# Moving six of the eight layer-norm applications from VectorE to ScalarE, with a GpSimd-computed shift and new engine orders

A Trainium2 kernel in raw Bass, reviewed for correctness before it was run.

## The reference

~~~python
import numpy as np
import jax
import jax.numpy as jnp
def _softmax(x, axis=-1):
    return jax.nn.softmax(x, axis=axis)
def _gelu(x):
    return jax.nn.gelu(x, approximate=True)
def _silu(x):
    return jax.nn.silu(x)
def _sigmoid(x):
    return jax.nn.sigmoid(x)
def _layernorm(x, axis=-1, eps=1e-05):
    m = jnp.mean(x, axis=axis, keepdims=True)
    v = jnp.var(x, axis=axis, keepdims=True)
    return (x - m) / jnp.sqrt(v + eps)
def _scatter_add(tgt, idx, src, axis=0):
    return tgt.at[idx].add(src)
def _segment_sum(src, seg, n):
    return jax.ops.segment_sum(src, seg, n)
kernel_name = 'mk_xattn_ffn_d1_seqx_r8_356559'
def setup_inputs(seed: int=0):
    np.random.seed(seed)
    _w = jnp.asarray
    def _rec_inputs():
        import jax
        import jax.numpy as jnp
        _rk = jax.random.key(seed)
        x = -0.000125 + 0.9999 * jax.random.normal(jax.random.fold_in(_rk, 1), (4, 256, 256), jnp.float32)
        _lenS = 256 - jax.random.randint(jax.random.fold_in(_rk, 7), (4,), 0, max(1, 256 // 4) + 1, jnp.int32)
        _lenS2 = 256 - jax.random.randint(jax.random.fold_in(_rk, 8), (4,), 0, max(1, 256 // 4) + 1, jnp.int32)
        _ctx_2048P = jax.random.normal(jax.random.fold_in(_rk, 11), (4, 16, 256), jnp.float32)
        _ctx_2048c = jax.random.dirichlet(jax.random.fold_in(_rk, 511), 0.3 * jnp.ones((16,), jnp.float32), (4, 256))
        _ctx_2048t = jnp.einsum('bsk,bkd->bsd', _ctx_2048c, _ctx_2048P)
        _ctx_2048t = _ctx_2048t * jax.lax.rsqrt(jnp.mean(jnp.square(_ctx_2048t)) + 1e-12) * 0.953939
        ctx_2048 = 4.13588e-05 + 0.999923 * (_ctx_2048t + 0.3 * jax.random.normal(jax.random.fold_in(_rk, 611), (4, 256, 256), jnp.float32))
        return (x, ctx_2048)
    x, ctx_2048 = _rec_inputs()
    def _L0_xattn_setup():
        import jax, jax.numpy as jnp
        import numpy as np
        D_MODEL = 256
        NUM_HEADS = 16
        HEAD_DIM = D_MODEL // NUM_HEADS
        key = jax.random.key(seed)
        ks = jax.random.split(key, 10)
        B, S, T = (4, 512, 128)
        s = 1.0 / np.sqrt(D_MODEL)
        inp = {'query': jax.random.normal(ks[0], (B, S, D_MODEL), jnp.float32), 'key_value': jax.random.normal(ks[1], (B, T, D_MODEL), jnp.float32), 'Wq': jax.random.normal(ks[2], (D_MODEL, D_MODEL), jnp.float32) * s, 'bq': jnp.zeros((D_MODEL,), jnp.float32), 'Wk': jax.random.normal(ks[3], (D_MODEL, D_MODEL), jnp.float32) * s, 'bk': jnp.zeros((D_MODEL,), jnp.float32), 'Wv': jax.random.normal(ks[4], (D_MODEL, D_MODEL), jnp.float32) * s, 'bv': jnp.zeros((D_MODEL,), jnp.float32), 'Wo': jax.random.normal(ks[5], (D_MODEL, D_MODEL), jnp.float32) * s, 'bo': jnp.zeros((D_MODEL,), jnp.float32)}
        return inp
    _L0_xattn_all = _L0_xattn_setup()
    _L0_xattn_in = {k: v for k, v in _L0_xattn_all.items() if k in ('Wq', 'bq', 'Wk', 'bk', 'Wv', 'bv', 'Wo', 'bo')}
    del _L0_xattn_all
    def _L0_ffn_setup():
        import jax, jax.numpy as jnp
        import numpy as np
        B, S, H = (4, 256, 256)
        E = 8
        F = H // E
        TOPK = 2
        LORA_R = 16
        LORA_SCALE = 1.0
        key = jax.random.key(seed)
        ks = jax.random.split(key, 7)
        x = jax.random.normal(ks[0], (B, S, H), dtype=jnp.float32)
        G = jax.random.normal(ks[1], (H, E), dtype=jnp.float32)
        gate_w = jax.random.normal(ks[2], (E, F, H), dtype=jnp.float32) * np.float32(np.sqrt(2.0 / H))
        up_w = jax.random.normal(ks[3], (E, F, H), dtype=jnp.float32) * np.float32(np.sqrt(2.0 / H))
        down_w = jax.random.normal(ks[4], (E, H, F), dtype=jnp.float32) * np.float32(np.sqrt(2.0 / F))
        lora_A = jax.random.normal(ks[5], (E, LORA_R, H), dtype=jnp.float32) * np.float32(np.sqrt(2.0 / H))
        lora_B = jax.random.normal(ks[6], (E, H, LORA_R), dtype=jnp.float32) * np.float32(np.sqrt(2.0 / LORA_R))
        return {'x': x, 'G': G, 'gate_w': gate_w, 'up_w': up_w, 'down_w': down_w, 'lora_A': lora_A, 'lora_B': lora_B}
    _L0_ffn_all = _L0_ffn_setup()
    _L0_ffn_in = {k: v for k, v in _L0_ffn_all.items() if k in ('G', 'gate_w', 'up_w', 'down_w', 'lora_A', 'lora_B')}
    del _L0_ffn_all
    return {'x': x, 'ctx_2048': ctx_2048, 'L0_xattn_Wq': _L0_xattn_in['Wq'], 'L0_xattn_bq': _L0_xattn_in['bq'], 'L0_xattn_Wk': _L0_xattn_in['Wk'], 'L0_xattn_bk': _L0_xattn_in['bk'], 'L0_xattn_Wv': _L0_xattn_in['Wv'], 'L0_xattn_bv': _L0_xattn_in['bv'], 'L0_xattn_Wo': _L0_xattn_in['Wo'], 'L0_xattn_bo': _L0_xattn_in['bo'], 'L0_ffn_G': _L0_ffn_in['G'], 'L0_ffn_gate_w': _L0_ffn_in['gate_w'], 'L0_ffn_up_w': _L0_ffn_in['up_w'], 'L0_ffn_down_w': _L0_ffn_in['down_w'], 'L0_ffn_lora_A': _L0_ffn_in['lora_A'], 'L0_ffn_lora_B': _L0_ffn_in['lora_B']}
def reference(x, ctx_2048, L0_xattn_Wq, L0_xattn_bq, L0_xattn_Wk, L0_xattn_bk, L0_xattn_Wv, L0_xattn_bv, L0_xattn_Wo, L0_xattn_bo, L0_ffn_G, L0_ffn_gate_w, L0_ffn_up_w, L0_ffn_down_w, L0_ffn_lora_A, L0_ffn_lora_B):
    import jax
    import jax.numpy as jnp
    def _L0_xattn_ref(query, key_value, Wq, bq, Wk, bk, Wv, bv, Wo, bo):
        import jax, jax.numpy as jnp
        import numpy as np
        D_MODEL = 256
        NUM_HEADS = 16
        HEAD_DIM = D_MODEL // NUM_HEADS
        B, S, _ = query.shape
        T = key_value.shape[1]
        Q = query @ Wq.T + bq
        K = key_value @ Wk.T + bk
        V = key_value @ Wv.T + bv
        Q = Q.reshape(B, S, NUM_HEADS, HEAD_DIM).transpose(0, 2, 1, 3)
        K = K.reshape(B, T, NUM_HEADS, HEAD_DIM).transpose(0, 2, 1, 3)
        V = V.reshape(B, T, NUM_HEADS, HEAD_DIM).transpose(0, 2, 1, 3)
        scale = 1.0 / np.sqrt(HEAD_DIM).astype(np.float32)
        scores = jnp.einsum('bhsd,bhtd->bhst', Q, K) * scale
        attn = jax.nn.softmax(scores, axis=-1)
        ctx = jnp.einsum('bhst,bhtd->bhsd', attn, V)
        ctx = ctx.transpose(0, 2, 1, 3).reshape(B, S, D_MODEL)
        return ctx @ Wo.T + bo
    def _L0_ffn_ref(x, G, gate_w, up_w, down_w, lora_A, lora_B):
        import jax, jax.numpy as jnp
        import numpy as np
        B, S, H = (4, 256, 256)
        E = 8
        F = H // E
        TOPK = 2
        LORA_R = 16
        LORA_SCALE = 1.0
        scores = jax.nn.softmax(jnp.einsum('bsh,he->bse', x, G), axis=-1)
        value, indices = jax.lax.top_k(scores, TOPK)
        onehot = jax.nn.one_hot(indices, E, dtype=value.dtype)
        w = jnp.einsum('bsk,bske->bse', value, onehot)
        gate = jax.nn.silu(jnp.einsum('bsh,efh->bsef', x, gate_w))
        up = jnp.einsum('bsh,efh->bsef', x, up_w)
        gated = gate * up
        out = jnp.einsum('bsef,bse,ehf->bsh', gated, w, down_w)
        lr = jnp.einsum('bsh,erh->bser', x, lora_A)
        out = out + LORA_SCALE * jnp.einsum('bser,bse,ehr->bsh', lr, w, lora_B)
        return out
    x = x + _L0_xattn_ref(_layernorm(x, axis=-1), ctx_2048, L0_xattn_Wq, L0_xattn_bq, L0_xattn_Wk, L0_xattn_bk, L0_xattn_Wv, L0_xattn_bv, L0_xattn_Wo, L0_xattn_bo)
    x = x + _L0_ffn_ref(_layernorm(x, axis=-1), L0_ffn_G, L0_ffn_gate_w, L0_ffn_up_w, L0_ffn_down_w, L0_ffn_lora_A, L0_ffn_lora_B)
    return x
_drawn_inputs = setup_inputs
def setup_inputs(seed=0):
    import zlib
    import numpy as np
    out = dict(_drawn_inputs(seed))
    spreads = {'L0_xattn_bq': (0.0, 0.1),
     'L0_xattn_bk': (0.0, 0.1),
     'L0_xattn_bv': (0.0, 0.1),
     'L0_xattn_bo': (0.0, 0.1)}
    factors = {}
    for name, (base, spread) in spreads.items():
        noise = np.random.default_rng([zlib.crc32(name.encode()), seed]).standard_normal(out[name].shape)
        drawn = base * np.exp(spread * noise) if base else spread * noise
        out[name] = jnp.asarray(drawn.astype(out[name].dtype))
    for name, factor in factors.items():
        out[name] = (out[name] * factor).astype(out[name].dtype)
    return out
~~~

## The kernel before

This version passed the check below.

Parts that the change does not touch are left out, as marked.

~~~python
from contextlib import ExitStack
import concourse.bass as bass
from concourse import mybir
F32 = mybir.dt.float32
F32R = mybir.dt.float32r
ALU = mybir.AluOpType
ACT = mybir.ActivationFunctionType
AX = mybir.AxisListType
P = 128
B, S, T, D = 4, 256, 256, 256
HEADS = 16
HD = D // HEADS
PAIRS = HEADS // 2
E, F, R = 8, 32, 16
EF, ER = E * F, E * R
KT = D // P
ST = S // P
TT = T // P
QUAD = 32
GROUPS = HEADS // 4
BLK = S // QUAD
EPS = 1e-5
SCALE = HD ** -0.5
NSTACK = 3
NWARM = 6
NPROB = 8
NWORK = 3
ROWS = 3 * QUAD
MROW = ROWS + HEADS
WORK_STAGES = {"xT", "k", "q", "v", "mrow", "o", "x2T", "low", "glu0", "glu1", "hT", "lT", "down"}
ON_POOL = {("xT", 2), ("xT", 3), ("k", 2), ("k", 3), ("q", 2), ("q", 3), ("x2T", 0), ("x2T", 1), ("x2T", 2),
           ("weigh", 0), ("weigh", 1), ("weigh", 2)}
ORDERS = {
    "tensor": """
        xT:0 k:0 q:0 k:1 xT:1 q:1 v:0 v:1 max:0.0-5 xT:2 max:0.6-10 bias:0 max:0.11-12 q:2
        max:0.13-14 k:2 max:0.15 max:1.0 xT:3 max:1.1 mrow:0 max:1.2-3 attn:0.0-1 max:1.4 attn:0.2
        max:1.5 attn:0.3 max:1.6 k:3 max:1.7-8 attn:0.4 pv:0.0 attn:0.5-6 max:1.9-10 q:3 max:1.11
        attn:0.7 max:1.12 attn:0.8-9 max:1.13-14 pv:0.1 max:1.15 attn:0.10-11 max:2.0 mrow:1 max:2.1
        attn:0.12-13 max:2.2 v:2 max:2.3 attn:0.14 max:2.4 attn:0.15 pv:0.2 attn:1.0-1 max:2.5-6
        pv:0.3 max:2.7 attn:1.2 max:2.8 attn:1.3-4 max:2.9-10 attn:1.5 pv:1.0 attn:1.6-7 max:2.11-12
        attn:1.8-9 max:2.13 o:0 attn:1.10 max:2.14-15 attn:1.11 pv:1.1 attn:1.12-13 v:3 max:3.0-1
        mrow:2 pv:1.2 attn:1.14 max:3.2-3 attn:1.15 x2T:0 max:3.4 attn:2.0 max:3.5 attn:2.1-2
        max:3.6-7 attn:2.3 pv:1.3 max:3.8 attn:2.4 max:3.9 attn:2.5 low:0 max:3.10 attn:2.6 max:3.11
        attn:2.7 o:1 max:3.12 attn:2.8 max:3.13 pv:2.0 max:3.14 attn:2.9 max:3.15 glu0:0 attn:2.10
        mrow:3 attn:2.11 pv:2.1 attn:2.12-13 glu1:0 attn:2.14-15 pv:2.2 attn:3.0-1 x2T:1 attn:3.2-3
        pv:2.3 attn:3.4-5 pv:3.0 attn:3.6-7 o:2 attn:3.8-9 pv:3.1 attn:3.10 lT:0 low:1 attn:3.11-12
        glu0:1 attn:3.13-14 pv:3.2 hT:0 attn:3.15 glu1:1 x2T:2 pv:3.3 down:0 o:3 lT:1 low:2 hT:1
        glu0:2 glu1:2 down:1 x2T:3 hT:2 lT:2 low:3 glu0:3 glu1:3 down:2 hT:3 lT:3 down:3
    """,
    "vector": """
        ln1:0 ctx:0 norm1:0 wk:0 ctx:1 xT:0 wq:0 ln1:1 k:0 norm1:1 q:0 xT:1 ln1:2 ln1:3 wv:0 norm1:2
        k:1 ctx:2 q:1 max:0.0-12 norm1:3 max:0.13-14 bias:0 max:0.15 max:1.0-8 pv:0.0 max:1.9-15
        max:2.0-2 pv:0.1 max:2.3-4 pv:0.2 max:2.5-8 pv:0.3 max:2.9-13 pv:1.0 o:0 max:2.14 ln2:0
        max:2.15 pv:1.1 max:3.0-1 norm2:0 max:3.2-5 pv:1.2 max:3.6-9 pv:1.3 route1:0 max:3.10-11
        route2:0 max:3.12-15 pv:2.0 o:1 ln2:1 pv:2.1 glu0:0 norm2:1 pv:2.2 route3:0 glu1:0 pv:2.3
        pv:3.0 o:2 ln2:2 pv:3.1 route1:1 norm2:2 route2:1 glu0:1 pv:3.2 route3:1 glu1:1 pv:3.3
        down:0 o:3 ln2:3 route1:2 route2:2 norm2:3 route3:2 glu0:2 glu1:2 down:1 x2T:3 route1:3
        route2:3 glu0:3 route3:3 glu1:3 weigh:3 down:2 down:3
    """,
    "scalar": """
        wk:0 wq:0 xT:0 k:0 wv:0 q:0 xT:1 wf:0 k:1 qload:0 q:1 qload:0.1 v:0 v:1 xT:2 q:2 k:2 mrow:0
        attn:0.0-3 xT:3 attn:0.4-6 k:3 attn:0.7-9 q:3 attn:0.10-13 mrow:1 attn:0.14-15 attn:1.0 v:2
        attn:1.1-13 mrow:2 attn:1.14-15 v:3 attn:2.0-1 x2T:0 attn:2.2-5 low:0 attn:2.6-10 exps:0
        attn:2.11-13 glu0:0 mrow:3 attn:2.14-15 attn:3.0-1 glu1:0 attn:3.2-7 x2T:1 attn:3.8-10 low:1
        attn:3.11 exps:1 attn:3.12 lT:0 attn:3.13 glu0:1 attn:3.14-15 glu1:1 hT:0 x2T:2 lT:1 low:2
        exps:2 hT:1 glu0:2 glu1:2 x2T:3 hT:2 low:3 lT:2 glu0:3 exps:3 glu1:3 hT:3 lT:3
    """,
    "gpsimd": """
        ln1:0 zeros:0 ln1:1 minus:0 ln1:2 zeros:1 ln1:3 ctx:3 zeros:2 xT:2 consts:0 q:2 k:2 ones:0
        xT:3 q:3 xo:0 k:3 xo:1 ln2:0 x2T:0 ln2:1 xo:2 xo:3 weigh:0 x2T:1 ln2:2 weigh:1 x2T:2 ln2:3
        weigh:2
    """,
    "sync": """
        wf:0 xload:2 ctx:2 ctx:3 xload:3 k:0 q:0 kload:0 q:1 loads:0 k:1 minus:1 qload:1 kload:1 q:2
        mrow:0 minus:2 k:2 qload:2 kload:2 mrow:1 k:3 q:3 kload:3 qload:3 mrow:2 mrow:3 down:0
        down:1 down:2 down:3
    """,
}
def plan(engine):
    stages = []
    for word in ORDERS[engine].split():
        name, _, at = word.partition(":")
        item, _, steps = at.partition(".")
        first, _, last = (steps or "0").partition("-")
        stages += [(name, int(item), i) for i in range(int(first), int(last or first) + 1)]
    return stages
def xattn_moe_kernel(nc, x, ctxT, wattn, wffn, woT, wdown, loraB, bq, bk, bv, bo, out):
    WORK, used = {}, 0
    for name, b, _ in plan("tensor"):
        if name in WORK_STAGES:
            WORK[name, b] = (used % NWORK, used // NWORK)
            used += 1
    WEIGHTS = {name: (n, slice(n * D, (n + 1) * D)) for n, name in enumerate(("wk", "wq", "wv"))}
    with ExitStack() as ctx:
        def sb(name, shape, dt=F32):
            return ctx.enter_context(nc.sbuf_tensor(name, shape, dt))
        def sem(name):
            return ctx.enter_context(nc.semaphore(name))
        s_bank = [ctx.enter_context(nc.psum_tensor(f"s_bank{i}", [P, ST, T], F32)) for i in range(2)]
        t_bank = [ctx.enter_context(nc.psum_tensor(f"t_bank{i}", [P, TT, S], F32)) for i in range(2)]
        u_bank = ctx.enter_context(nc.psum_tensor("u_bank", [P, 2, S], F32))
        work = [ctx.enter_context(nc.psum_tensor(f"work{i}", [P, 2, S], F32)) for i in range(NWORK)]
        WA, WF = 3 * D, 2 * EF + ER + E
        wa_hi, wa_lo = sb("wa_hi", [P, KT, WA], F32R), sb("wa_lo", [P, KT, WA], F32R)
        wf_hi, wf_lo = sb("wf_hi", [P, KT, WF], F32R), sb("wf_lo", [P, KT, WF], F32R)
        wo = sb("wo", [P, KT, D])
        wd = sb("wd", [P, EF // P, D])
        lb = sb("lb", [P, D])
        bq_sb, bk_sb = sb("bq_sb", [P, KT]), sb("bk_sb", [P, KT])
        bv_sb, bo_sb = sb("bv_sb", [P, KT]), sb("bo_sb", [P, D])
        ident = sb("ident", [P, P])
        earlier = sb("earlier", [P, E, E])
        mhalf = sb("mhalf", [P, ST])
        xs = sb("xs", [P, B, ST, D])
        xo = sb("xo", [P, 2, ST, D])
        cT = sb("cT", [P, 2, KT, T])
        cT_hi, cT_lo = sb("cT_hi", [P, 2, KT, T], F32R), sb("cT_lo", [P, 2, KT, T], F32R)
        stats = sb("stats", [P, 2, B, ST, 6])
        mv = sb("mv", [P, 2, B, ST, 2])
        vare = sb("vare", [P, 2, B, ST])
        rstd = sb("rstd", [P, 2, B, ST])
        xn = sb("xn", [P, 2, ST, D])
        xT_hi, xT_lo = sb("xT_hi", [P, 2, KT, S], F32R), sb("xT_lo", [P, 2, KT, S], F32R)
        k_hi, k_lo = sb("k_hi", [P, KT, T], F32R), sb("k_lo", [P, KT, T], F32R)
        q_hi, q_lo = sb("q_hi", [P, KT, S], F32R), sb("q_lo", [P, KT, S], F32R)
        vaug = sb("vaug", [P, 3, TT, HEADS, QUAD])
        kstack = [sb(f"kstack{i}", [P, HEADS, T], F32R) for i in range(NSTACK)]
        qstack = [sb(f"qstack{i}", [P, PAIRS, S], F32R) for i in range(NSTACK)]
        rowmax = sb("rowmax", [P, 2, ST, HEADS])
        probs = sb("probs", [P, NPROB, TT, S])
        flat_probs = probs[:].rearrange("p n t s -> p (n t s)")
        wa = flat_probs[:, 0:KT * WA].rearrange("p (k o) -> p k o", k=KT)
        wf = flat_probs[:, KT * WA:KT * (WA + WF)].rearrange("p (k o) -> p k o", k=KT)
        uT = sb("uT", [P, GROUPS, BLK, QUAD])
        rden = sb("rden", [P, GROUPS, BLK])
        un = sb("un", [P, 2, BLK, 2, HD])
        attnT = sb("attnT", [P, 2, S])
        x2 = xs
        whole = {name: sb(f"{name}_whole", [P, 2, S]) for name in ("xT", "x2T", "k", "q")}
        low = sb("low", [P, ST, ER + E])
        top = sb("top", [P, ST])
        below, ex, rank = sb("below", [P, ST, E]), sb("ex", [P, ST, E]), sb("rank", [P, ST, E])
        ahead, tied = sb("ahead", [P, ST, E, E]), sb("tied", [P, ST, E, E])
        esum, einv = sb("esum", [P, ST]), sb("einv", [P, ST])
        wexp = sb("wexp", [P, ST, E])
        th = sb("th", [P, ST, EF])
        hid = sb("hid", [P, ST, EF])
        hidT = sb("hidT", [P, EF // P, S])
        lw = sb("lw", [P, ST, ER])
        lT = sb("lT", [P, S])
        res = sb("res", [P, 2, ST, D])
        k_parts = nc.dram_tensor("k_parts", [2, 2, D, T], F32, kind="Internal").ap()
        q_parts = nc.dram_tensor("q_parts", [2, 2, D, S], F32, kind="Internal").ap()
        x_in = [sem(f"x_in{b}") for b in range(B)]
        c_in = [sem(f"c_in{b}") for b in range(B)]
        wk_in, wq_in, wv_in, wf_in = sem("wk_in"), sem("wq_in"), sem("wv_in"), sem("wf_in")
        bias_in, value_bias_in = sem("bias_in"), sem("value_bias_in")
        wo_in, wd_in = sem("wo_in"), sem("wd_in")
        consts, earlier_ready = sem("consts"), sem("earlier_ready")
        kzero, khalf = sem("kzero"), sem("khalf")
        kminus = [sem(f"kminus{i}") for i in range(NSTACK)]
        vones = sem("vones")
        wa_hi_ready, wa_lo_ready = sem("wa_hi_ready"), sem("wa_lo_ready")
        wf_hi_ready, wf_ready = sem("wf_hi_ready"), sem("wf_ready")
        work_ready = [sem(f"work_ready{i}") for i in range(NWORK)]
        work_free = [sem(f"work_free{i}") for i in range(NWORK)]
        moments = [sem(f"moments{w}") for w in (1, 2)]
        rstd_ready = [sem(f"rstd_ready{w}") for w in (1, 2)]
        xn_ready = [sem(f"xn_ready{w}") for w in (1, 2)]
        dve_chain = sem("dve_chain")
        pool_chain = sem("pool_chain")
        hi_ready = [sem(f"hi_ready{w}") for w in (1, 2)]
        c_ready = sem("c_ready")
        khi_ready, qhi_ready = sem("khi_ready"), sem("qhi_ready")
        k_stored, q_stored = sem("k_stored"), sem("q_stored")
        k_stacked = [sem(f"k_stacked{i}") for i in range(NSTACK)]
        q_stacked = [sem(f"q_stacked{i}") for i in range(NSTACK)]
        pool_parts = {name: sem(f"{name}_parts") for name in ("xT", "x2T", "k", "q")}
        q_late = sem("q_late")
        s_ready, max_done = sem("s_ready"), sem("max_done")
        mrow_ready = [sem(f"mrow_ready{b}") for b in range(B)]
        t_ready, exp_done = sem("t_ready"), sem("exp_done")
        pv_done, u_read = sem("pv_done"), sem("u_read")
        attn_ready = sem("attn_ready")
        bias_product, bias_ready = sem("bias_product"), sem("bias_ready")
        xo_ready = sem("xo_ready")
        below_ready, e_ready = sem("below_ready"), sem("e_ready")
        th_ready = sem("th_ready")
        weights_ready, weighed = sem("weights_ready"), sem("weighed")
        stored = [sem(f"stored{b}") for b in range(B)]
        def pooled(name, b):
            return sum((name, n) in ON_POOL for n in range(b + 1))
        def wait_parts(engine, name, b):
            if (name, b) in ON_POOL:
                engine.wait_ge(pool_parts[name], pooled(name, b))
            else:
                bank, turn = WORK[name, b]
                engine.wait_ge(work_free[bank], turn + 1)
        def weigh(engine, b):
            engine.wait_ge(weights_ready, b + 1)
            for st in ("glu0", "glu1"):
                gb, gt = WORK[st, b]
                engine.wait_ge(work_free[gb], gt + 1)
            for t in range(ST):
                units = hid[:, t].rearrange("p (e f) -> p e f", e=E)
                ins = engine.tensor_tensor(units, units, wexp[:, t].unsqueeze(2).to_broadcast([P, E, F]), ALU.mult)
            ins.then_inc(weighed, 1)
            if b:
                tb, tt = WORK["lT", b - 1]
                engine.wait_ge(work_ready[tb], tt + 1)
            for t in range(ST):
                ins = engine.tensor_tensor(lw[:, t].rearrange("p (e r) -> p e r", e=E),
                                           low[:, t, 0:ER].rearrange("p (e r) -> p e r", e=E),
                                           wexp[:, t].unsqueeze(2).to_broadcast([P, E, R]), ALU.mult)
            ins.then_inc(weighed, 1)
        def wait_context(engine, b):
            engine.wait_ge(c_in[b], 16)
            if b >= 2:
                for reader in ("k", "v"):
                    bank, turn = WORK[reader, b - 2]
                    engine.wait_ge(work_ready[bank], turn + 1)
        def query_stack(engine, b, half):
            engine.wait_ge(q_stored, 32 * (b + 1))
# ... lines 224 to 226 left out
            for g, part in enumerate((0, 1, 0)):
                engine.dma_start(qstack[b % NSTACK][QUAD * g:QUAD * (g + 1), pairs].bitcast(F32),
                                 q_parts[b % 2, part].rearrange("(p r) s -> r p s", r=QUAD)[:, pairs])\
                    .then_inc(q_late if half else q_stacked[b % NSTACK], 16)
        block = ctx.enter_context(nc.Block())
        @block.sync
        def _(sp):
            wview = wattn.rearrange("(k p) o -> p k o", p=P)
            sp.dma_start(xs[:, 0], x[0].rearrange("(t p) d -> p t d", p=P)).then_inc(x_in[0], 16)
            sp.dma_start(wa[:, :, 0:D], wview[:, :, 0:D]).then_inc(wk_in, 16)
            sp.dma_start(wa[:, :, D:2 * D], wview[:, :, D:2 * D]).then_inc(wq_in, 16)
            sp.dma_start(cT[:, 1], ctxT[1].rearrange("(k p) t -> p k t", p=P)).then_inc(c_in[1], 16)
            sp.dma_start(wa[:, :, 2 * D:3 * D], wview[:, :, 2 * D:3 * D]).then_inc(wv_in, 16)
            sp.dma_start(xs[:, 1], x[1].rearrange("(t p) d -> p t d", p=P)).then_inc(x_in[1], 16)
            sp.dma_start(bv_sb[:], bv).then_inc(value_bias_in, 16)
            sp.dma_start(bo_sb[:], bo.partition_broadcast(P)).then_inc(value_bias_in, 16)
# ... lines 243 to 246 left out
            for name, b, i in plan("sync"):
# ... lines 248 to 281 left out
                if name == "xload":
                    sp.dma_start(xs[:, b], x[b].rearrange("(t p) d -> p t d", p=P)).then_inc(x_in[b], 16)
                if name == "wf":
                    sp.dma_start(wf, wffn.rearrange("(k p) o -> p k o", p=P)).then_inc(wf_in, 16)
                if name == "loads":
                    output_loads()
                if name == "minus":
                    sp.wait_ge(kminus[0], 1)
                    sp.wait_ge(kzero, b + 1)
                    sp.dma_start(kstack[b][ROWS:MROW].bitcast(F32), kstack[0][ROWS:MROW].bitcast(F32)).then_inc(kminus[b], 16)
                if name == "mrow":
                    bank, turn = WORK["mrow", b]
                    sp.wait_ge(work_free[bank], turn + 1)
                    rows = qstack[b % NSTACK][ROWS:MROW].bitcast(F32)
                    sp.dma_start(rows[:, 2:PAIRS], rows[:, 0:1].to_broadcast([HEADS, PAIRS - 2, S]))\
                        .then_inc(mrow_ready[b], 16)
                if name == "down":
                    bank, turn = WORK["down", b]
                    sp.wait_ge(work_free[bank], turn + 1)
                    sp.dma_start(out[b].rearrange("(t p) d -> p t d", p=P), res[:, b % 2]).then_inc(stored[b], 16)
# ... lines 302 to 304 left out
        def _(pool):
            chain = [0]
            def link(ins):
                chain[0] += 1
                ins.then_inc(pool_chain, 1)
                pool.wait_ge(pool_chain, chain[0])
            pool.memset(mhalf[:], -0.5).then_inc(consts, 1)
            link(pool.memset(ident[:], 0.0))
            pool.affine_select(out=ident[:], in_=ident[:], compare_op=ALU.not_equal, fill=1.0, base=0,
                               pattern=[[-1, P]], channel_multiplier=1).then_inc(consts, 1)
# ... lines 315 to 318 left out
                    z = z[:, HEADS // 2:]
                pool.memset(z, 0.0).then_inc(kzero, 1)
                pool.wait_ge(kzero, i + 1)
            def own_rows():
                pool.wait_ge(khalf, 1)
                rows = kstack[0][ROWS:MROW]
                pool.affine_select(out=rows, in_=rows, compare_op=ALU.not_equal, fill=-1.0, base=0,
                                   pattern=[[-1, HEADS], [0, T]], channel_multiplier=1).then_inc(kminus[0], 1)
                pool.wait_ge(kminus[0], 1)
            def other_constants():
                link(pool.memset(earlier[:], 1.0))
                pool.affine_select(out=earlier[:], in_=earlier[:], compare_op=ALU.is_ge, fill=0.0, base=-1,
                                   pattern=[[1, E], [-1, E]], channel_multiplier=0).then_inc(earlier_ready, 1)
                pool.wait_ge(earlier_ready, 1)
                pool.wait_ge(wf_hi_ready, 1)
                pool.tensor_tensor(wf_lo[:], wf, wf_hi[:].bitcast(F32), ALU.subtract).then_inc(wf_ready, 1)
                pool.wait_ge(wf_ready, 1)
            for name, b, i in plan("gpsimd"):
                if name in ("ln1", "ln2"):
                    w = int(name == "ln2")
                    pool.wait_ge(moments[w], b + 1)
                    link(pool.tensor_scalar(vare[:, w, b], mv[:, w, b, :, 1], EPS, None, ALU.add))
                    pool.tensor_tensor(rstd[:, w, b], vare[:, w, b], mhalf[:], ALU.pow).then_inc(rstd_ready[w], 1)
                    pool.wait_ge(rstd_ready[w], b + 1)
                if name in ("xT", "x2T", "k", "q"):
                    hi, lo = {"xT": (xT_hi[:, 0], xT_lo[:, 0]), "x2T": (xT_hi[:, 1], xT_lo[:, 1]),
                              "k": (k_hi[:], k_lo[:]), "q": (q_hi[:], q_lo[:])}[name]
                    bank, turn = WORK[name, b]
                    pool.wait_ge(work_free[bank], turn + 1)
                    if name in ("k", "q"):
                        pool.wait_ge(k_stored if name == "k" else q_stored, 32 * b)
                    pool.tensor_tensor(lo, whole[name][:], hi.bitcast(F32), ALU.subtract).then_inc(pool_parts[name], 1)
                    pool.wait_ge(pool_parts[name], pooled(name, b))
                if name == "weigh":
                    weigh(pool, b)
                    pool.wait_ge(weighed, 2 * b + 2)
                if name == "ctx":
                    wait_context(pool, b)
                    pool.wait_ge(c_ready, b)
                    link(pool.tensor_scalar(cT_hi[:, b % 2], cT[:, b % 2], 1.0, None, ALU.mult))
                    pool.tensor_tensor(cT_lo[:, b % 2], cT[:, b % 2], cT_hi[:, b % 2].bitcast(F32), ALU.subtract)\
                        .then_inc(c_ready, 1)
                    pool.wait_ge(c_ready, b + 1)
                if name == "minus":
                    own_rows()
                if name == "zeros":
                    zero_stack(b)
                if name == "ones":
                    for n in range(3):
# ... lines 368 to 371 left out
                if name == "xo":
                    pool.wait_ge(bias_ready, 1)
                    if b >= 2:
                        pool.wait_ge(moments[1], b - 1)
                    for t in range(ST):
                        pool.tensor_tensor(xo[:, b % 2, t], xs[:, b, t], bo_sb[:], ALU.add).then_inc(xo_ready, 1)
                    pool.wait_ge(xo_ready, ST * (b + 1))
        @block.scalar
        def _(act):
            act.dma_start(cT[:, 0], ctxT[0].rearrange("(k p) t -> p k t", p=P)).then_inc(c_in[0], 16)
            act.dma_start(bk_sb[:], bk).then_inc(bias_in, 16)
            act.dma_start(bq_sb[:], bq).then_inc(bias_in, 16)
            for name, b, i in plan("scalar"):
                if (name, b) in WORK:
                    bank, turn = WORK[name, b]
                if name in WEIGHTS:
                    n, at = WEIGHTS[name]
                    act.wait_ge((wk_in, wq_in, wv_in)[n], 16)
                    act.copy(wa_hi[:, :, at], wa[:, :, at]).then_inc(wa_hi_ready, 1)
                if name == "qload":
                    query_stack(act, b, i)
                if name == "wf":
                    act.wait_ge(wf_in, 16)
                    act.copy(wf_hi[:], wf).then_inc(wf_hi_ready, 1)
                if name in ("xT", "x2T"):
                    w = int(name == "x2T")
                    act.wait_ge(work_ready[bank], turn + 1)
                    if (name, b) in ON_POOL:
                        if pooled(name, b) > 1:
                            act.wait_ge(pool_parts[name], pooled(name, b) - 1)
                    act.copy(xT_hi[:, w], work[bank][:]).then_inc(hi_ready[w], 1)
                    if (name, b) in ON_POOL:
                        act.copy(whole[name][:], work[bank][:]).then_inc(work_free[bank], 1)
                if name in ("k", "q"):
                    dst, bias, done, kept = (k_hi, bk_sb, khi_ready, k_stored) if name == "k" else (q_hi, bq_sb, qhi_ready, q_stored)
                    act.wait_ge(work_ready[bank], turn + 1)
                    act.wait_ge(bias_in, 32)
                    if b:
                        act.wait_ge(kept, 32 * b)
                    if pooled(name, b) > 1:
                        act.wait_ge(pool_parts[name], pooled(name, b) - 1)
                    for o in range(KT):
                        ins = act.activation(dst[:, o], work[bank][:, o], ACT.Identity, bias=bias[:, o:o + 1])
                    ins.then_inc(done, 1)
                    if (name, b) in ON_POOL:
                        for o in range(KT):
                            ins = act.activation(whole[name][:, o], work[bank][:, o], ACT.Identity, bias=bias[:, o:o + 1])
                        ins.then_inc(work_free[bank], 1)
                if name == "v":
                    act.wait_ge(work_ready[bank], turn + 1)
                    if b >= 3:
                        act.wait_ge(pv_done, GROUPS * (b - 2))
                    act.copy(vaug[:, b % 3, :, :, 0:HD], work[bank][:].rearrange("p t (h d) -> p t h d", d=HD))\
                        .then_inc(work_free[bank], 1)
                if name == "mrow":
                    act.wait_ge(work_ready[bank], turn + 1)
                    act.copy(qstack[b % NSTACK][ROWS:MROW, 0:2], work[bank][0:HEADS, 0:1].to_broadcast([HEADS, 2, S])).then_inc(work_free[bank], 1)
                if name == "attn":
                    n = HEADS * b + i
                    act.wait_ge(t_ready, n + 1)
# ... lines 432 to 434 left out
                    if n >= NPROB:
                        act.wait_ge(pv_done, (n - NPROB) // 4 + 1)
                    act.activation(probs[:, n % NPROB], t_bank[n % 2][:], ACT.Exp, scale=SCALE).then_inc(exp_done, 1)
                if name == "low":
                    act.wait_ge(work_ready[bank], turn + 1)
                    if b:
                        act.wait_ge(weighed, 2 * b)
                    act.copy(low[:], work[bank][:, :, D - ER - E:D]).then_inc(work_free[bank], 1)
                if name == "exps":
                    act.wait_ge(below_ready, b + 1)
                    act.activation(ex[:], below[:], ACT.Exp).then_inc(e_ready, 1)
                if name in ("glu0", "glu1"):
                    act.wait_ge(work_ready[bank], turn + 1)
                    act.activation(th[:, int(name[3])], work[bank][:, 0], ACT.Tanh, scale=0.5).then_inc(th_ready, 1)
                if name in ("hT", "lT"):
                    act.wait_ge(work_ready[bank], turn + 1)
                    if b:
                        db, dt = WORK["down", b - 1]
                        act.wait_ge(work_ready[db], dt + 1)
                    if name == "hT":
                        act.copy(hidT[:], work[bank][:]).then_inc(work_free[bank], 1)
                    else:
                        act.copy(lT[:], work[bank][:, 0]).then_inc(work_free[bank], 1)
        @block.vector
        def _(dve):
            chain = [0]
            def link(ins):
                chain[0] += 1
                ins.then_inc(dve_chain, 1)
# ... lines 464 to 474 left out
            for name, b, i in plan("vector"):
# ... lines 476 to 490 left out
                if name in ("norm1", "norm2"):
# ... lines 492 to 494 left out
                    if b:
                        tb, tt = WORK["x2T" if w else "xT", b - 1]
                        dve.wait_ge(work_ready[tb], tt + 1)
                    for t in range(ST):
                        ins = dve.tensor_scalar(xn[:, w, t], src[:, t], mv[:, w, b, t, 0:1], rstd[:, w, b, t:t + 1],
                                                ALU.subtract, ALU.mult)
                    ins.then_inc(xn_ready[w], 1)
                if name in ("xT", "x2T"):
                    w = int(name == "x2T")
# ... lines 504 to 520 left out
                if name == "max":
                    n = HEADS * b + i
                    dve.wait_ge(s_ready, n + 1)
                    dve.tensor_reduce(rowmax[:, b % 2, :, i], s_bank[n % 2][:], AX.X, ALU.max).then_inc(max_done, 1)
                if name == "pv":
                    n = GROUPS * b + i
# ... lines 527 to 532 left out
                    if i % 2:
                        link(ins)
                        if b and i == 1:
                            ob, ot = WORK["o", b - 1]
                            dve.wait_ge(work_ready[ob], ot + 1)
                        dve.transpose(attnT[:, i // 2], un[:, i // 2]).then_inc(attn_ready, 1)
                if name == "o":
                    dve.wait_ge(work_ready[bank], turn + 1)
                    dve.wait_ge(xo_ready, ST * (b + 1))
                    ins = dve.tensor_tensor(x2[:, b], work[bank][:], xo[:, b % 2], ALU.add)
# ... lines 543 to 566 left out
                if name == "route3":
# ... lines 568 to 572 left out
                    link(dve.scalar_tensor_tensor(out=ex[:], in0=rank[:], scalar=1.5, in1=ex[:], op0=ALU.is_lt,
                                                  op1=ALU.mult))
                    dve.tensor_tensor(wexp[:], ex[:], wide(einv[:]), ALU.mult).then_inc(weights_ready, 1)
                if name in ("glu0", "glu1"):
                    t = int(name[3])
                    dve.wait_ge(th_ready, ST * b + t + 1)
                    if b and t == 0:
                        tb, tt = WORK["hT", b - 1]
                        dve.wait_ge(work_ready[tb], tt + 1)
                    link(dve.scalar_tensor_tensor(out=hid[:, t], in0=th[:, t], scalar=1.0, in1=work[bank][:, 0],
                                                  op0=ALU.add, op1=ALU.mult))
                    dve.scalar_tensor_tensor(out=hid[:, t], in0=work[bank][:, 1], scalar=0.5, in1=hid[:, t],
                                             op0=ALU.mult, op1=ALU.mult).then_inc(work_free[bank], 1)
                if name == "weigh":
                    weigh(dve, b)
                if name == "down":
                    dve.wait_ge(work_ready[bank], turn + 1)
                    if b >= 2:
                        dve.wait_ge(stored[b - 2], 16)
                    dve.tensor_tensor(res[:, b % 2], work[bank][:], x2[:, b], ALU.add).then_inc(work_free[bank], 1)
        @block.tensor
        def _(pe):
# ... lines 595 to 605 left out
            for name, b, i in plan("tensor"):
# ... lines 607 to 611 left out
                if name in ("xT", "x2T"):
                    w = int(name == "x2T")
                    pe.wait_ge(xn_ready[w], b + 1)
                    for k in range(KT):
                        for t in range(ST):
                            ins = pe.transpose(dst[:, k, t * P:(t + 1) * P], xn[:, w, t, k * P:(k + 1) * P], ident[:])
                    ins.then_inc(work_ready[bank], 1)
                if name == "k":
                    pe.wait_ge(wa_lo_ready, 1)
                    pe.wait_ge(c_ready, b + 1)
                    for o in range(KT):
                        ins = product(dst[:, o], lambda i, k: wap[i][:, k, o * P:(o + 1) * P], lambda j, k: cp[j][:, b % 2, k])
                    ins.then_inc(work_ready[bank], 1)
                if name == "q":
                    pe.wait_ge(wa_lo_ready, 2)
                    wait_parts(pe, "xT", b)
                    for o in range(KT):
                        ins = product(dst[:, o], lambda i, k: wap[i][:, k, D + o * P:D + (o + 1) * P],
                                      lambda j, k: xp[j][:, 0, k])
                    ins.then_inc(work_ready[bank], 1)
                if name == "v":
                    pe.wait_ge(wa_lo_ready, 3)
                    pe.wait_ge(c_ready, b + 1)
                    for t in range(TT):
                        ins = product(dst[:, t], lambda i, k: cp[i][:, b % 2, k, t * P:(t + 1) * P],
                                      lambda j, k: wap[j][:, k, 2 * D:3 * D])
                    ins.then_inc(work_ready[bank], 1)
                if name == "bias":
                    pe.wait_ge(wo_in, 16)
# ... lines 641 to 661 left out
                if name == "mrow":
                    pe.wait_ge(max_done, HEADS * (b + 1))
                    for t in range(ST):
                        ins = pe.transpose(dst[0:HEADS, 0, t * P:(t + 1) * P], rowmax[:, b % 2, t], ident[:])
                    ins.then_inc(work_ready[bank], 1)
                if name == "attn":
                    n = HEADS * b + i
                    if n >= 2:
                        pe.wait_ge(exp_done, n - 1)
                    if i == 0:
                        mb, mt = WORK["mrow", b]
                        pe.wait_ge(work_free[mb], mt + 1)
                        if b < NSTACK:
                            pe.wait_ge(kminus[b], 16 if b else 1)
                    elif i == 4:
                        pe.wait_ge(mrow_ready[b], 16)
# ... lines 678 to 699 left out
                if name == "o":
                    pe.wait_ge(wo_in, 16)
                    pe.wait_ge(attn_ready, 2 * (b + 1))
                    for t in range(ST):
                        for k in range(2):
                            ins = pe.matmul(dst[:, t], attnT[:, k, t * P:(t + 1) * P], wo[:, k], start=(k == 0),
                                            stop=(k == 1))
                    ins.then_inc(work_ready[bank], 1)
                if name in ("low", "glu0", "glu1"):
                    if name == "low":
                        pe.wait_ge(wf_ready, 1)
                        wait_parts(pe, "x2T", b)
                        for t in range(ST):
                            ins = product(dst[:, t], lambda i, k: xp[i][:, 1, k, t * P:(t + 1) * P],
                                          lambda j, k: wfp[j][:, k, WF - D:WF])
                    else:
                        t = int(name[3])
                        ins = product(dst[:].rearrange("p o f -> p (o f)"),
                                      lambda i, k: xp[i][:, 1, k, t * P:(t + 1) * P],
                                      lambda j, k: wfp[j][:, k, 0:2 * EF])
                    ins.then_inc(work_ready[bank], 1)
                if name == "hT":
                    pe.wait_ge(weighed, 2 * b + 1)
                    for k in range(EF // P):
                        for t in range(ST):
                            ins = pe.transpose(dst[:, k, t * P:(t + 1) * P], hid[:, t, k * P:(k + 1) * P], ident[:])
                    ins.then_inc(work_ready[bank], 1)
                if name == "lT":
                    pe.wait_ge(weighed, 2 * b + 2)
                    for t in range(ST):
                        ins = pe.transpose(dst[:, 0, t * P:(t + 1) * P], lw[:, t], ident[:])
                    ins.then_inc(work_ready[bank], 1)
                if name == "down":
                    if b == 0:
# ... lines 734 to 737 left out
                    for t in range(ST):
# ... lines 739 to 741 left out
                        ins = pe.matmul(dst[:, t], lT[:, at], lb[:], start=False, stop=True)
                    ins.then_inc(work_ready[bank], 1)
def kernel(**inputs):
    import numpy as np
# ... lines 746 to 764 left out
    for name, v in arrays.items():
        arrays[name] = v = np.ascontiguousarray(v)
        args.append(nc.dram_tensor(name, v.shape, mybir.dt.from_np(v.dtype), kind="ExternalInput").ap())
    args.append(nc.dram_tensor("out", [B, S, D], F32, kind="ExternalOutput").ap())
# ... lines 769 to 772 left out
~~~

## The change

VectorE is the busiest engine, so the change moves the normalisation of `norm1:1-3` and `norm2:0-2` onto ScalarE. GpSimd already computes `rstd`. It now also forms `shift = -mean * rstd`, so that ScalarE can write `xn` as one `Identity` activation per row tile with per-partition scale and bias. The `vector` and `scalar` orders are rewritten to match, and a new semaphore pair `shift_ready` carries the handoff.

~~~diff
--- before.py
+++ after.py
@@ -29,8 +29,9 @@
 MROW = ROWS + HEADS
 WORK_STAGES = {"xT", "k", "q", "v", "mrow", "o", "x2T", "low", "glu0", "glu1", "hT", "lT", "down"}
 ON_POOL = {("xT", 2), ("xT", 3), ("k", 2), ("k", 3), ("q", 2), ("q", 3), ("x2T", 0), ("x2T", 1), ("x2T", 2),
            ("weigh", 0), ("weigh", 1), ("weigh", 2)}
+ON_ACT = {("norm1", 1), ("norm1", 2), ("norm1", 3), ("norm2", 0), ("norm2", 1), ("norm2", 2)}
 ORDERS = {
     "tensor": """
         xT:0 k:0 q:0 k:1 xT:1 q:1 v:0 v:1 max:0.0-5 xT:2 max:0.6-10 bias:0 max:0.11-12 q:2
         max:0.13-14 k:2 max:0.15 max:1.0 xT:3 max:1.1 mrow:0 max:1.2-3 attn:0.0-1 max:1.4 attn:0.2
@@ -47,23 +48,23 @@
         glu0:1 attn:3.13-14 pv:3.2 hT:0 attn:3.15 glu1:1 x2T:2 pv:3.3 down:0 o:3 lT:1 low:2 hT:1
         glu0:2 glu1:2 down:1 x2T:3 hT:2 lT:2 low:3 glu0:3 glu1:3 down:2 hT:3 lT:3 down:3
     """,
     "vector": """
-        ln1:0 ctx:0 norm1:0 wk:0 ctx:1 xT:0 wq:0 ln1:1 k:0 norm1:1 q:0 xT:1 ln1:2 ln1:3 wv:0 norm1:2
-        k:1 ctx:2 q:1 max:0.0-12 norm1:3 max:0.13-14 bias:0 max:0.15 max:1.0-8 pv:0.0 max:1.9-15
+        ln1:0 ctx:0 norm1:0 wk:0 ctx:1 xT:0 wq:0 ln1:1 k:0 q:0 xT:1 ln1:2 ln1:3 wv:0
+        k:1 ctx:2 q:1 max:0.0-12 max:0.13-14 bias:0 max:0.15 max:1.0-8 pv:0.0 max:1.9-15
         max:2.0-2 pv:0.1 max:2.3-4 pv:0.2 max:2.5-8 pv:0.3 max:2.9-13 pv:1.0 o:0 max:2.14 ln2:0
-        max:2.15 pv:1.1 max:3.0-1 norm2:0 max:3.2-5 pv:1.2 max:3.6-9 pv:1.3 route1:0 max:3.10-11
-        route2:0 max:3.12-15 pv:2.0 o:1 ln2:1 pv:2.1 glu0:0 norm2:1 pv:2.2 route3:0 glu1:0 pv:2.3
-        pv:3.0 o:2 ln2:2 pv:3.1 route1:1 norm2:2 route2:1 glu0:1 pv:3.2 route3:1 glu1:1 pv:3.3
+        max:2.15 pv:1.1 max:3.0-1 max:3.2-5 pv:1.2 max:3.6-9 pv:1.3 route1:0 max:3.10-11
+        route2:0 max:3.12-15 pv:2.0 o:1 ln2:1 pv:2.1 glu0:0 pv:2.2 route3:0 glu1:0 pv:2.3
+        pv:3.0 o:2 ln2:2 pv:3.1 route1:1 route2:1 glu0:1 pv:3.2 route3:1 glu1:1 pv:3.3
         down:0 o:3 ln2:3 route1:2 route2:2 norm2:3 route3:2 glu0:2 glu1:2 down:1 x2T:3 route1:3
         route2:3 glu0:3 route3:3 glu1:3 weigh:3 down:2 down:3
     """,
     "scalar": """
-        wk:0 wq:0 xT:0 k:0 wv:0 q:0 xT:1 wf:0 k:1 qload:0 q:1 qload:0.1 v:0 v:1 xT:2 q:2 k:2 mrow:0
+        wk:0 wq:0 xT:0 k:0 wv:0 q:0 norm1:1 xT:1 wf:0 k:1 qload:0 q:1 qload:0.1 norm1:2 v:0 v:1 xT:2 norm1:3 q:2 k:2 mrow:0
         attn:0.0-3 xT:3 attn:0.4-6 k:3 attn:0.7-9 q:3 attn:0.10-13 mrow:1 attn:0.14-15 attn:1.0 v:2
-        attn:1.1-13 mrow:2 attn:1.14-15 v:3 attn:2.0-1 x2T:0 attn:2.2-5 low:0 attn:2.6-10 exps:0
-        attn:2.11-13 glu0:0 mrow:3 attn:2.14-15 attn:3.0-1 glu1:0 attn:3.2-7 x2T:1 attn:3.8-10 low:1
-        attn:3.11 exps:1 attn:3.12 lT:0 attn:3.13 glu0:1 attn:3.14-15 glu1:1 hT:0 x2T:2 lT:1 low:2
+        attn:1.1-13 mrow:2 attn:1.14-15 v:3 attn:2.0 norm2:0 attn:2.1 x2T:0 attn:2.2-5 low:0 attn:2.6-10 exps:0
+        attn:2.11-13 glu0:0 mrow:3 attn:2.14-15 attn:3.0-1 glu1:0 attn:3.2-3 norm2:1 attn:3.4-7 x2T:1 attn:3.8-10 low:1
+        attn:3.11 exps:1 attn:3.12 lT:0 attn:3.13 glu0:1 attn:3.14-15 glu1:1 norm2:2 hT:0 x2T:2 lT:1 low:2
         exps:2 hT:1 glu0:2 glu1:2 x2T:3 hT:2 low:3 lT:2 glu0:3 exps:3 glu1:3 hT:3 lT:3
     """,
     "gpsimd": """
         ln1:0 zeros:0 ln1:1 minus:0 ln1:2 zeros:1 ln1:3 ctx:3 zeros:2 xT:2 consts:0 q:2 k:2 ones:0
@@ -118,8 +119,9 @@
         stats = sb("stats", [P, 2, B, ST, 6])
         mv = sb("mv", [P, 2, B, ST, 2])
         vare = sb("vare", [P, 2, B, ST])
         rstd = sb("rstd", [P, 2, B, ST])
+        minus_mean, shift = sb("minus_mean", [P, 2, B, ST]), sb("shift", [P, 2, B, ST])
         xn = sb("xn", [P, 2, ST, D])
         xT_hi, xT_lo = sb("xT_hi", [P, 2, KT, S], F32R), sb("xT_lo", [P, 2, KT, S], F32R)
         k_hi, k_lo = sb("k_hi", [P, KT, T], F32R), sb("k_lo", [P, KT, T], F32R)
         q_hi, q_lo = sb("q_hi", [P, KT, S], F32R), sb("q_lo", [P, KT, S], F32R)
@@ -165,8 +167,9 @@
         work_ready = [sem(f"work_ready{i}") for i in range(NWORK)]
         work_free = [sem(f"work_free{i}") for i in range(NWORK)]
         moments = [sem(f"moments{w}") for w in (1, 2)]
         rstd_ready = [sem(f"rstd_ready{w}") for w in (1, 2)]
+        shift_ready = [sem(f"shift_ready{w}") for w in (1, 2)]
         xn_ready = [sem(f"xn_ready{w}") for w in (1, 2)]
         dve_chain = sem("dve_chain")
         pool_chain = sem("pool_chain")
         hi_ready = [sem(f"hi_ready{w}") for w in (1, 2)]
@@ -339,8 +342,13 @@
                     pool.wait_ge(moments[w], b + 1)
                     link(pool.tensor_scalar(vare[:, w, b], mv[:, w, b, :, 1], EPS, None, ALU.add))
                     pool.tensor_tensor(rstd[:, w, b], vare[:, w, b], mhalf[:], ALU.pow).then_inc(rstd_ready[w], 1)
                     pool.wait_ge(rstd_ready[w], b + 1)
+                    if (f"norm{w + 1}", b) in ON_ACT:
+                        link(pool.tensor_scalar(minus_mean[:, w, b], mv[:, w, b, :, 0], -1.0, None, ALU.mult))
+                        pool.tensor_tensor(shift[:, w, b], minus_mean[:, w, b], rstd[:, w, b], ALU.mult)\
+                            .then_inc(shift_ready[w], 1)
+                        pool.wait_ge(shift_ready[w], sum((f"norm{w + 1}", n) in ON_ACT for n in range(b + 1)))
                 if name in ("xT", "x2T", "k", "q"):
                     hi, lo = {"xT": (xT_hi[:, 0], xT_lo[:, 0]), "x2T": (xT_hi[:, 1], xT_lo[:, 1]),
                               "k": (k_hi[:], k_lo[:]), "q": (q_hi[:], q_lo[:])}[name]
                     bank, turn = WORK[name, b]
@@ -392,8 +400,18 @@
                     query_stack(act, b, i)
                 if name == "wf":
                     act.wait_ge(wf_in, 16)
                     act.copy(wf_hi[:], wf).then_inc(wf_hi_ready, 1)
+                if name in ("norm1", "norm2"):
+                    w = int(name == "norm2")
+                    act.wait_ge(shift_ready[w], sum((name, n) in ON_ACT for n in range(b + 1)))
+                    if b:
+                        tb, tt = WORK["x2T" if w else "xT", b - 1]
+                        act.wait_ge(work_ready[tb], tt + 1)
+                    for t in range(ST):
+                        ins = act.activation(xn[:, w, t], xs[:, b, t], ACT.Identity, bias=shift[:, w, b, t:t + 1],
+                                             scale=rstd[:, w, b, t:t + 1])
+                    ins.then_inc(xn_ready[w], 1)
                 if name in ("xT", "x2T"):
                     w = int(name == "x2T")
                     act.wait_ge(work_ready[bank], turn + 1)
                     if (name, b) in ON_POOL:
~~~

## The check

The check is the build for the chip, then a run in the instruction-level simulator with its race detector on. The run must end, and the outputs must be finite and agree with the reference within bounds. The ways it can end:

A. it passes
B. a data race: two accesses to the same memory (SBUF, PSUM or DRAM) that nothing orders, a PSUM bank conflict among them
C. a semaphore race: a wait that different increments can meet, or an increment or clear that is not ordered with a wait and can change what the wait sees
D. deadlock or hang: instructions wait on each other for ever, whether the build finds the cycle, the simulator stops, or the run times out
E. NaN or inf turns up in an output or on the way
F. wrong values: finite, but they differ from the reference by more than the check allows
G. a read of memory that was never written or still holds another tile's data, or an access out of bounds
H. the build refuses the kernel: no space, an operand or instruction that the hardware rules do not allow, or a check of the builder such as low-precision accumulation
I. the chip stops the program with an error

## The review, before the run

**Order across engines (the riskiest part).** Every engine runs its `ORDERS` list strictly in sequence. Moving a producer to another engine therefore adds edges between lists, and the `tensor` list is unchanged.

- PE runs `attn:1.14 max:3.2-3 attn:1.15 x2T:0 max:3.4 attn:2.0`.
- ACT now runs `attn:1.14-15 v:3 attn:2.0 norm2:0 attn:2.1 x2T:0`.
- PE's `x2T:0` begins with `pe.wait_ge(xn_ready[w], b + 1)`, which is `xn_ready[1] >= 1`.
- `norm2:0` is gone from the `vector` list, so the only first increment of `xn_ready[1]` is ACT's `norm2:0`.
- ACT reaches `norm2:0` only after `attn:2.0`. That stage has n = 16·2 + 0 = 32 and waits with `act.wait_ge(t_ready, n + 1)`, so it needs 33.
- The `n + 1` wait implies one `t_ready` increment per PE `attn` step. When PE stands at `x2T:0` it has issued `attn:0.0` to `attn:1.15`, which is 32 steps.
- The 33rd is `attn:2.0`, which lies behind `x2T:0` in PE's own list.

PE waits for ACT's `norm2:0`, and ACT waits for PE's `attn:2.0`. The cycle closes whatever the timing. In the old version `norm2:0` sat on VectorE, where nothing before it needed `attn:2.0`.

The other engines then stop too:
- DVE stops at `max:3.4` (`s_ready >= 53`), which is also behind PE's `x2T:0`.
- GpSimd finishes `ln2:0` and stops at its `x2T:0`, waiting for ACT's `work_free`.

**The same test on the other moved stages.**
- `norm2:1`: ACT places it after `attn:3.2-3`, while PE has `attn:3.0-1 x2T:1 attn:3.2-3`. This is a second cycle of the same kind.
- `norm2:2`: ACT has `glu1:1 norm2:2`, and PE has `glu1:1 x2T:2`. This is safe.
- `norm1:1`: it follows ACT's `q:0`, and PE issues `q:0` before `xT:1`. Safe.
- `norm1:2`: it follows `q:1`, and PE issues `q:1` before `xT:2`. Safe.
- `norm1:3`: it follows ACT's `xT:2`, which PE issues before `xT:3`. Safe.

**`xn` reuse and `xn_ready`.** `xn` has one slot per w. ACT waits on `work_ready` of `xT` or `x2T` at `b - 1` before overwriting it. Two engines now increment `xn_ready`, but the chain through PE's transposes orders DVE's first increment before ACT's on `norm1`. It likewise orders ACT's third before DVE's fourth on `norm2`. Neither a data race nor a semaphore race follows.

**`shift_ready` counts.** GpSimd increments only for members of `ON_ACT`. `norm1` b = 1, 2, 3 gives 1, 2, 3, and `norm2` b = 0, 1, 2 gives 1, 2, 3. ACT's `sum(...)` waits for the same numbers.

**`xs` reads from ACT.** The path DMA, DVE statistics, `moments`, GpSimd, `shift_ready`, ACT orders the load before the read. For `norm2` the same path follows DVE's `o` write. `x2 = xs` is overwritten by `o:b` only after that batch's attention, which depends on `xn_ready`.

**`minus_mean`, `shift`, `rstd`.** Each (w, b) has its own bytes. `link` separates the two GpSimd instructions, and `rstd_ready` is waited for first.

**Operands and space.** The Trainium skill's ScalarE page ("ScalarE: Activation LUTs") gives `func(scale * in + bias)` with `[128,1]` pointer operands for both, so the activation is legal. The new tiles take 128 bytes per partition, and the shown tiles total about 209 KB of the roughly 213 KB usable.

**Numerics.** `x*rstd - mean*rstd` in fp32 differs from `(x - mean)*rstd` only by rounding, because the mean is small.

**Least trusted place:** `attn:2.0 norm2:0 attn:2.1 x2T:0` in the `scalar` list, read against `attn:1.15 x2T:0 max:3.4 attn:2.0` in the `tensor` list.

Chances: A 3%, B 1%, C 1%, D 92%, E 0.5%, F 1%, G 0.5%, H 0.7%, I 0.3%.

Forecast: D

## The result

The version deadlocked.

~~~text
DeadlockException: Deadlock detected!
simulate(): machine quiescent with 30 timeline(s) still parked — deadlock:
  core 0 I-167: parked on SemWait { wait: SyncWait { sync_type: semaphore, id: 131, ant_name: Some("work_free0"), wait_mode: sem_ge_imm, wait_value: Some(9), wait_reg: None }, receive_overhead_ns: 0 }
  core 0 I-1801: parked on DeviceAcquire { device: Engine { engine: PE, component: WAIT_STAGE }, role: OTHER, parts: DeviceParts { mask: 65535, mode: 0 } }
  core 0 I-1801: parked on SemWait { wait: SyncWait { sync_type: semaphore, id: 141, ant_name: Some("xn_ready2"), wait_mode: sem_ge_imm, wait_value: Some(1), wait_reg: None }, receive_overhead_ns: 29 }
  core 0 I-1802: parked on DeviceAcquire { device: Engine { engine: PE, component: WAIT_STAGE }, role: OTHER, parts: DeviceParts { mask: 65535, mode: 0 } }
  core 0 I-1803: parked on DeviceAcquire { device: Engine { engine: PE, component: WAIT_STAGE }, role: OTHER, parts: DeviceParts { mask: 65535, mode: 0 } }
  core 0 I-1804: parked on DeviceAcquire { device: Engine { engine: PE, component: WAIT_STAGE }, role: OTHER, parts: DeviceParts { mask: 65535, mode: 0 } }
  core 0 I-1806: parked on DeviceAcquire { device: Engine { engine: PE, component: WAIT_STAGE }, role: OTHER, parts: DeviceParts { mask: 65535, mode: 0 } }
  core 0 I-1807: parked on DeviceAcquire { device: Engine { engine: PE, component: WAIT_STAGE }, role: OTHER, parts: DeviceParts { mask: 65535, mode: 0 } }
  core 0 I-1810: parked on DeviceAcquire { device: Engine { engine: PE, component: WAIT_STAGE }, role: OTHER, parts: DeviceParts { mask: 65535, mode: 0 } }
  core 0 I-291: parked on SemWait { wait: SyncWait { sync_type: semaphore, id: 133, ant_name: Some("work_free2"), wait_mode: sem_ge_imm, wait_value: Some(7), wait_reg: None }, receive_overhead_ns: 35 }
  core 0 I-293: parked on DeviceAcquire { device: Engine { engine: Pool, component: WAIT_STAGE }, role: OTHER, parts: DeviceParts { mask: 65535, mode: 0 } }
  core 0 I-556: parked on SemWait { wait: SyncWait { sync_type: semaphore, id: 168, ant_name: Some("t_ready"), wait_mode: sem_ge_imm, wait_value: Some(33), wait_reg: None }, receive_overhead_ns: 4 }
  core 0 I-962: parked on SemWait { wait: SyncWait { sync_type: semaphore, id: 162, ant_name: Some("s_ready"), wait_mode: sem_ge_imm, wait_value: Some(53), wait_reg: None }, receive_overhead_ns: 7 }
  core 0 I-964: parked on DeviceAcquire { device: Engine { engine: DVE, component: WAIT_STAGE }, role: OTHER, parts: DeviceParts { mask: 65535, mode: 0 } }
[cut]
~~~

## The repair

A later version passed the same check. Against the failing version:

~~~diff
--- before.py
+++ after.py
@@ -55,20 +55,20 @@
         max:2.15 pv:1.1 max:3.0-1 max:3.2-5 pv:1.2 max:3.6-9 pv:1.3 route1:0 max:3.10-11
         route2:0 max:3.12-15 pv:2.0 o:1 ln2:1 pv:2.1 glu0:0 pv:2.2 route3:0 glu1:0 pv:2.3
         pv:3.0 o:2 ln2:2 pv:3.1 route1:1 route2:1 glu0:1 pv:3.2 route3:1 glu1:1 pv:3.3
         down:0 o:3 ln2:3 route1:2 route2:2 norm2:3 route3:2 glu0:2 glu1:2 down:1 x2T:3 route1:3
         route2:3 glu0:3 route3:3 glu1:3 weigh:3 down:2 down:3
     """,
     "scalar": """
         wk:0 wq:0 xT:0 k:0 wv:0 q:0 norm1:1 xT:1 wf:0 k:1 qload:0 q:1 qload:0.1 norm1:2 v:0 v:1 xT:2 norm1:3 q:2 k:2 mrow:0
         attn:0.0-3 xT:3 attn:0.4-6 k:3 attn:0.7-9 q:3 attn:0.10-13 mrow:1 attn:0.14-15 attn:1.0 v:2
-        attn:1.1-13 mrow:2 attn:1.14-15 v:3 attn:2.0 norm2:0 attn:2.1 x2T:0 attn:2.2-5 low:0 attn:2.6-10 exps:0
-        attn:2.11-13 glu0:0 mrow:3 attn:2.14-15 attn:3.0-1 glu1:0 attn:3.2-3 norm2:1 attn:3.4-7 x2T:1 attn:3.8-10 low:1
+        attn:1.1-13 mrow:2 attn:1.14-15 v:3 norm2:0 attn:2.0-1 x2T:0 attn:2.2-5 low:0 attn:2.6-10 exps:0
+        attn:2.11-13 glu0:0 mrow:3 attn:2.14-15 attn:3.0-1 norm2:1 glu1:0 attn:3.2-7 x2T:1 attn:3.8-10 low:1
         attn:3.11 exps:1 attn:3.12 lT:0 attn:3.13 glu0:1 attn:3.14-15 glu1:1 norm2:2 hT:0 x2T:2 lT:1 low:2
         exps:2 hT:1 glu0:2 glu1:2 x2T:3 hT:2 low:3 lT:2 glu0:3 exps:3 glu1:3 hT:3 lT:3
     """,
     "gpsimd": """
         ln1:0 zeros:0 ln1:1 minus:0 ln1:2 zeros:1 ln1:3 ctx:3 zeros:2 xT:2 consts:0 q:2 k:2 ones:0
         xT:3 q:3 xo:0 k:3 xo:1 ln2:0 x2T:0 ln2:1 xo:2 xo:3 weigh:0 x2T:1 ln2:2 weigh:1 x2T:2 ln2:3
         weigh:2
     """,
     "sync": """
~~~

## Why

**Code order first.** Each engine walks its own `ORDERS` list from left to right.

- The `tensor` list, which the change did not touch, reads `attn:1.14 max:3.2-3 attn:1.15 x2T:0 max:3.4 attn:2.0`. On PE, `x2T:0` comes before `attn:2.0`.
- The `scalar` list after the change reads `attn:1.14-15 v:3 attn:2.0 norm2:0 attn:2.1 x2T:0`. On ACT, `attn:2.0` comes before `norm2:0`.

**Who waits for whom.**

- PE at `x2T:0` executes `pe.wait_ge(xn_ready[w], b + 1)`, which is `xn_ready2 >= 1`. With `norm2:0` gone from the `vector` list, the first increment of that semaphore can come only from ACT's `norm2:0`.
- ACT stands one stage earlier, at `attn:2.0`. There n = 16·2 + 0 = 32, and `act.wait_ge(t_ready, n + 1)` asks for 33.
- By `x2T:0`, PE has issued `attn:0.0` to `attn:1.15`, which is 32 steps. The 33rd is its own `attn:2.0`, behind `x2T:0`.

Neither engine can move. No timing avoids this, because both edges are fixed by list order.

**The message matches.** The tool shows waits on `xn_ready2` at 1 and `t_ready` at 33. The other parked waits follow:

- `s_ready` at 53 is DVE at `max:3.4` (16·3 + 4 + 1), which PE also has behind `x2T:0`.
- Counting work stages in the `tensor` list, `x2T:0` is number 20 from zero, so bank 2, turn 6. GpSimd's `x2T:0` therefore waits for `work_free2 >= 7`.
- `mrow:3` is number 24, so bank 0, turn 8. The sync engine's `mrow` waits for `work_free0 >= 9`.

GpSimd has passed `ln2:0` to reach its `x2T:0`, so `shift_ready` was already satisfied. The handoff to ACT was not what failed.

**The repair.** `v:3 norm2:0 attn:2.0-1 x2T:0` puts the producer ahead of `attn:2.0`. What ACT needs from PE before `norm2:0` now lies ahead of `x2T:0` in the `tensor` list, so the cycle is gone.

The second edit, `attn:3.0-1 norm2:1 glu1:0 attn:3.2-7`, removes a cycle of the same kind. The failing `scalar` list had `attn:3.2-3 norm2:1`, while PE has `attn:3.0-1 x2T:1 attn:3.2-3`. ACT at `attn:3.2` would ask for `t_ready >= 51`, PE would have issued 50 `attn` steps, and PE would be waiting for `xn_ready2 >= 2`.

The repair cures the fault: it removes the circular order and no wait is weakened. Placing `norm2:1` ahead of `glu1:0` rather than just after it is not needed for this cycle, since PE issues `glu1:0` before `x2T:1`.

The repair leaves the `shift` computation, the new activation, the `norm1` placements, `norm2:2` and the `vector` list as they were in the failing version, so none of them had to change to remove the deadlock.

**Not settled.** The run stopped at the first cycle, so the second rests on the lists alone. No run of a version with only the first edit is shown. The tool text does not name the engine of every parked instruction; the placement above comes from matching wait values. No timing of either version is shown.

## On a chip

Yes. The cycle is made of semaphore waits and in-order instruction streams, so the same program would hang on hardware; the Trainium skill's "Debugging Trainium Hangs" gives an unsatisfiable set of semaphore waits as a cause of kernel hangs, ended by the execution timeout. No chip run is shown.

## The review in hindsight

The review was right. The deciding step was to set the new `scalar` order beside the unchanged `tensor` order and count: "When PE stands at `x2T:0` it has issued `attn:0.0` to `attn:1.15`, which is 32 steps", against ACT's need for 33. It predicted `xn_ready[1] >= 1`, the 33 on `t_ready`, `s_ready >= 53` on DVE and GpSimd stopped at its `x2T:0`, all of which agree with the tool text.

It went on to test every other moved stage and named `norm2:1` as a second cycle, and the repair moves both stages. It called `norm2:2` and the three `norm1` placements safe, and the passing version keeps them. It did not list the sync engine among the stopped ones, which does not affect the forecast.

## What to carry to other kernels

When a producer stage moves to another engine in a kernel with hand-written per-engine orders, compare its new place with the consumer's list. Everything the new engine needs from the consumer's engine before it reaches the producer has to lie ahead of the consumer in that engine's list; a wait supplied by a third engine has to be followed back in the same way.
Count semaphore increments up to the consumer and compare them with the waits that stand before the producer on its new engine. One stage too late is enough to close a cycle, and the same check must be made for every moved stage, since a run stops at the first.
